# A change to a kernel

A Trainium2 kernel in raw Bass. Each change is traced through the code before it is run; then its result is given, and at the end why.

## The inputs

From the reference program:

~~~python
kernel_name = 'mk_decoder_preln_d4_seqx_r8_66ca7a'
~~~

The reference program's inputs, by name, type and shape:

~~~text
x: float32 [1, 1024, 128]
ctx_1024: float32 [1, 6404, 128]
mask_SxS_bc0: bool [1024, 1024]
mask_BxSxS2_if1: int32 [1, 1024, 6404]
mask_BxS2_bk0: bool [1, 6404]
mask_BxS2_if0: int32 [1, 6404]
L0_attn_Wq: float32 [128, 128]
L0_attn_Wk: float32 [32, 128]
L0_attn_Wv: float32 [32, 128]
L0_attn_Wp: float32 [128, 128]
L0_attn_q_gain: float32 [16]
L0_xattn_Wq: float32 [128, 128]
L0_xattn_Wk: float32 [128, 128]
L0_xattn_Wv: float32 [128, 128]
L0_xattn_hist_W: float32 [128, 256]
L0_xattn_hist_b: float32 [256]
L0_xattn_hist_ln_g: float32 [256]
L0_xattn_hist_ln_b: float32 [256]
L0_xattn_ctx_W1: float32 [256, 64]
L0_xattn_ctx_b1: float32 [64]
L0_xattn_ctx_W2: float32 [64, 1]
L0_xattn_ctx_b2: float32 [1]
L0_xattn_kg_W1: float32 [256, 128]
L0_xattn_kg_b1: float32 [128]
L0_xattn_kg_ln_g: float32 [128]
L0_xattn_kg_ln_b: float32 [128]
L0_xattn_kg_W2: float32 [128, 144]
L0_xattn_kg_b2: float32 [144]
L0_xattn_proj_W: float32 [128, 128]
L0_xattn_proj_b: float32 [128]
L0_ffn_Wg: float32 [128, 8]
L0_ffn_W1: float32 [8, 128, 256]
L0_ffn_W2: float32 [8, 256, 128]
L1_attn_time_decay: float32 [128]
L1_attn_time_first: float32 [128]
L1_attn_time_mix_k: float32 [1, 1, 128]
L1_attn_time_mix_v: float32 [1, 1, 128]
L1_attn_time_mix_r: float32 [1, 1, 128]
L1_attn_W_key: float32 [128, 128]
L1_attn_W_value: float32 [128, 128]
L1_attn_W_receptance: float32 [128, 128]
L1_attn_W_output: float32 [128, 128]
L1_xattn_Wq: float32 [128, 128]
L1_xattn_Wk: float32 [128, 128]
L1_xattn_Wv: float32 [128, 128]
L1_xattn_Wo: float32 [128, 128]
L1_xattn_bo: float32 [128]
L1_ffn_W1: float32 [128, 512]
L1_ffn_b1: float32 [512]
L1_ffn_W2: float32 [512, 128]
L1_ffn_b2: float32 [128]
L2_attn_w_qkv: float32 [384, 128]
L2_attn_w_out: float32 [128, 128]
L2_attn_b_out: float32 [128]
L2_attn_proj: float32 [8, 16, 128]
L2_xattn_q_w: float32 [128, 128]
L2_xattn_q_b: float32 [128]
L2_xattn_kv_w: float32 [128, 256]
L2_xattn_kv_b: float32 [256]
L2_xattn_proj_w: float32 [128, 128]
L2_xattn_proj_b: float32 [128]
L2_ffn_gate_w: bfloat16 [32, 128]
L2_ffn_bias: float32 [32]
L2_ffn_W1: bfloat16 [32, 128, 64]
L2_ffn_W3: bfloat16 [32, 128, 64]
L2_ffn_W2: bfloat16 [32, 64, 128]
L2_ffn_sw1: bfloat16 [64, 128]
L2_ffn_sw3: bfloat16 [64, 128]
L2_ffn_sw2: bfloat16 [128, 64]
L3_attn_Wq: float32 [4, 128, 128]
L3_attn_Wk: float32 [4, 128, 128]
L3_attn_Wv: float32 [4, 128, 128]
L3_attn_Wg: float32 [4, 128, 128]
L3_attn_Wo: float32 [4, 128, 128]
L3_attn_W1: float32 [4, 128, 256]
L3_attn_W2: float32 [4, 256, 128]
L3_attn_ln_scale: float32 [128]
L3_attn_ln_bias: float32 [128]
L3_attn_gn_scale: float32 [4, 128]
L3_attn_gn_bias: float32 [4, 128]
L3_xattn_Wk: float32 [128, 128]
L3_xattn_bk: float32 [128]
L3_xattn_Wv: float32 [128, 128]
L3_xattn_bv: float32 [128]
L3_xattn_Wq: float32 [128, 128]
L3_xattn_bq: float32 [128]
L3_xattn_Woff: float32 [80, 128]
L3_xattn_boff: float32 [80]
L3_xattn_Wo: float32 [128, 128]
L3_xattn_bo: float32 [128]
L3_ffn_W1: float32 [8, 128, 512]
L3_ffn_b1: float32 [8, 512]
L3_ffn_W2: float32 [8, 512, 128]
L3_ffn_b2: float32 [8, 128]
~~~

## The kernel

This version passes the check below. Parts that the changes do not touch are left out, as marked.

~~~python
from contextlib import ExitStack
import concourse.bass as bass
from concourse import mybir
P = 128
T = 1024
NT = T // P
D = 128
H = 16
HD = D // H
S = 6404
KT = (S + P - 1) // P
SP = KT * P
BANK = 512
# ... lines 14 to 16 left out
AX = mybir.AxisListType
# ... lines 18 to 32 left out
class Stage:
# ... lines 34 to 42 left out
    def sb(self, name, shape, dt=F32):
        return self.ctx.enter_context(self.nc.sbuf_tensor(self.unique(name), shape, dt))
    def sem(self, name):
        sem = self.nc.alloc_semaphore(self.unique(name))
        Stage.used.append(sem)
# ... lines 48 to 68 left out
    def sb(self, name, shape, dt=F32):
        return self.ctx.enter_context(self.nc.sbuf_tensor(name, shape, dt))
# ... lines 71 to 75 left out
def setup(k, need):
# ... lines 77 to 81 left out
    with Stage(nc) as s:
# ... lines 83 to 89 left out
        pieces = []
# ... lines 91 to 111 left out
        def _(dve):
# ... lines 113 to 115 left out
            nc.vector.tensor_scalar(k.lower[:], k.ident[:], LOWER, None, ALU.mult).then_inc(zeroed, 1)
# ... lines 117 to 139 left out
        both = s.sb("both", [P, NT, 2])
# ... lines 141 to 204 left out
def row(k, name, n, at=0):
    return k.dram[name][at:at + n].partition_broadcast(P)
def project(k, srcT, tiles, w, n, dst, bias=None, act=None):
    nc = k.nc
    per = BANK // n
# ... lines 210 to 355 left out
def choice_ffn(k):
    nc, dr = k.nc, k.dram
    E, F = 8, 256
# ... lines 359 to 542 left out
        same = s.sb("same", [P, P])
# ... lines 544 to 586 left out
            sums = g.sem("sums")
# ... lines 588 to 652 left out
def routed_ffn(k):
    nc, dr = k.nc, k.dram
    E, F, TOP = 32, 64, 4
    PLACES = 2 * (2 * 256) * TOP // E
    PAIRS = E // 2
    with Stage(nc) as s:
# ... lines 659 to 663 left out
        with Stage(nc) as g:
            raw = g.sb("raw", [P, 3, E * F], BF16)
            before = g.sb("before", [P, P])
# ... lines 667 to 672 left out
            keys = g.sb("keys", [P, NT, E])
# ... lines 674 to 743 left out
        with Stage(nc) as g:
# ... lines 745 to 755 left out
            def _(pe):
# ... lines 757 to 770 left out
                def down_product(q):
                    pe.wait_ge(hid_ready, q + 1)
                    for t in range(NT):
                        m = P if q < PAIRS else F
                        w = wc[:, q, :] if q < PAIRS else k.wT["L2_ffn_sw2"][:]
                        last = nc.tensor.matmul(k.ps[:, 6 + t // 4, (t % 4) * P:(t % 4 + 1) * P],
                                                hid[0:m, q % 2, t * P:(t + 1) * P], w, start=(q == 0 and t % 4 == 0), stop=(q == PAIRS),
                                                skip_group_check=True)
# ... lines 779 to 812 left out
ONE = PARTS * HD
SHIFT = ONE + 1
ROWS = SHIFT + 3
SLOT = 64
# ... lines 817 to 820 left out
PAIRS = H // 2
def attend(k, tiles, q, keys, values, out, key_mask=None, mask8=None, causal=False):
# ... lines 823 to 826 left out
    NC, NG = len(chunks), len(kgroups)
    def span(t, c):
        lo, hi = chunks[c]
# ... lines 830 to 842 left out
    def items_of(p, par):
        first, last = isinstance(p, int) and p == 0, isinstance(p, int) and p == PAIRS - 1
# ... lines 845 to 858 left out
    with Stage(nc) as s:
        kstack = s.sb("kstack", [P, tiles, 2, SLOT], BF16)
        qstack = s.sb("qstack", [P, 2, NT, 2, SLOT], BF16)
        kturned = s.sb("kturned", [P, 2, n_keys], BF16)
        qturned = s.sb("qturned", [P, 2, T], BF16)
        vstack = s.sb("vstack", [P, 2, tiles, 2, HD + 1])
        left = s.sb("left", [P, max(tiles, NT), 2, HD])
        probs = s.sb("probs", [P, 4, T])
        maxima = s.sb("maxima", [P, 2 * NT, NC])
# ... lines 868 to 870 left out
        sums = s.sb("sums", [P, BANK])
# ... lines 872 to 880 left out
        ring_free = s.sem("ring_free")
        dve_order = s.sem("dve_order")
        shift_ready = s.sem("shift_ready")
        scores_filled = s.sem("scores_filled")
# ... lines 885 to 888 left out
        def ring(j):
            return 5 + j % 3
# ... lines 891 to 893 left out
        def split(e, o, src, stack, first, second, third, last_step=None):
# ... lines 895 to 916 left out
        def _(pool):
            pool.wait_ge(cleared, N_CLEAR)
            def value_stack(pp, par):
                src = values[:, :, 16 * pp:16 * pp + 16].rearrange("p t (a d) -> p t a d", a=2)
                nc.gpsimd.tensor_copy(vstack[:, par, :, :, 0:HD], src).then_inc(values_ready, 1)
# ... lines 922 to 934 left out
        def _(pe):
            def ring_item(item, pp, par, base, j):
                bank = ring(j)
                pe.wait_ge(ring_free, base + max(j - 2, 0)) if not (isinstance(base, int) and base + max(j - 2, 0) == 0) else None
# ... lines 939 to 951 left out
                elif item[0] == "chunk":
                    _, a, t, c = item
                    if (a, t, c) == (0, 0, 0):
                        pe.wait_ge(ring_free, base + j)
                    lo, hi = span(t, c)
                    rows = slice(a * SLOT, a * SLOT + SHIFT)
# ... lines 958 to 964 left out
            def scores(p, par, n):
# ... lines 966 to 968 left out
                rows = slice(a * SLOT, a * SLOT + ROWS)
                for b in range(2):
# ... lines 971 to 973 left out
                    masked = [] if mask8 is None else [t - 4 * b] if causal else range(4)
                    masked = [m for m in masked if 0 <= m < 4]
# ... lines 976 to 982 left out
                last.then_inc(scores_filled, 1)
            def weigh(p, par, t):
# ... lines 985 to 989 left out
                for a in range(2):
                    for b in range(2):
                        at = 32 * (2 * a + b)
# ... lines 993 to 1001 left out
            def phase(p, par):
# ... lines 1003 to 1006 left out
                at, third = 0, 0
                def some_items():
# ... lines 1009 to 1013 left out
                    at = upto
                for t in range(tiles):
# ... lines 1016 to 1025 left out
                    if not more and not last_phase:
                        pe.wait_ge(ring_free, base + len(items))
# ... lines 1028 to 1030 left out
            pe.wait_ge(ring_free, G)
# ... lines 1032 to 1036 left out
        def _(act):
            def phase(p, par):
                first = isinstance(p, int) and p == 0
                for n in range(2 * tiles):
                    act.wait_ge(scores_filled, 2 * tiles * p + n + 1)
# ... lines 1042 to 1044 left out
                    nc.scalar.activation(probs[:, (2 * tiles * par + n) % 4, q0:], score_buffer(n)[:, q0:], ACT.Exp,
                                         scale=(1.0 if mask8 is None else 1.0 / STEP8)).then_inc(probs_ready, 1)
# ... lines 1047 to 1053 left out
        def _(dve):
            def ring_item(o, item, pp, par, base, j):
# ... lines 1056 to 1063 left out
                elif item[0] == "chunk":
                    _, a, t, c = item
                    lo, hi = span(t, c)
# ... lines 1067 to 1069 left out
                    else:
                        if j >= 4:
                            dve.wait_ge(ring_free, base + j - 3)
                        last = nc.vector.tensor_tensor_reduce(junk[:, j % 4, 0:hi - lo], k.ps[:, bank, 0:hi - lo],
                                                              mask8[:, t, lo:hi].bitcast(mybir.dt.uint8), 1.0, -3.0e38,
# ... lines 1075 to 1084 left out
                last.then_inc(ring_free, 1)
                if item == prepare[-2]:
                    dve.wait_ge(ring_free, base + j + 1)
                    place_shift(o, par)
            def place_shift(o, par):
                o.step(nc.vector.tensor_reduce(shift[:], maxima[:], AX.X, ALU.max, negate=True))
                if mask8 is not None:
# ... lines 1092 to 1096 left out
                parts = [qstack[:, par, :, :, SHIFT + i].rearrange("p t a -> p a t") for i in range(3)]
                whole = shift[:].rearrange("p (a t) -> p a t", a=2)
                rest = shift_left[:].rearrange("p (a t) -> p a t", a=2)
                o.step(nc.vector.tensor_copy(parts[0], whole))
                o.step(nc.vector.tensor_tensor(rest, whole, parts[0], ALU.subtract))
                o.step(nc.vector.tensor_copy(parts[1], rest))
                o.step(nc.vector.tensor_tensor(rest, rest, parts[1], ALU.subtract))
                nc.vector.tensor_copy(parts[2], rest).then_inc(shift_ready, 1)
            nc.vector.memset(kstack[:], 0.0).then_inc(cleared, 1)
            nc.vector.memset(qstack[:], 0.0).then_inc(cleared, 1)
            nc.vector.memset(vstack[:], 1.0).then_inc(cleared, 1)
            nc.vector.memset(sums[:], 0.0).then_inc(cleared, 1)
            dve.wait_ge(cleared, 4)
            nc.vector.memset(kstack[:, :, :, SHIFT:ROWS], 1.0).then_inc(cleared, 1)
            nc.vector.memset(qstack[:, :, :, :, ONE:ONE + 1], 1.0).then_inc(cleared, 1)
            if key_mask is not None:
# ... lines 1113 to 1115 left out
            if causal:
                nc.vector.memset(maxima[:], -3.0e38).then_inc(no_maxima, 1)
# ... lines 1118 to 1129 left out
            phases(dve, phase, mask8 is not None)
            p = PAIRS - 1
            ring_item(InOrder(dve, dve_order, before(p, PREP, 2) + 2), ("sums",), p, 1, before(p, G, 1) + 1, 0)
def context_turned(k, s):
# ... lines 1134 to 1137 left out
    with Stage(nc) as g:
        rows = g.sb("rows", [P, KT, D])
# ... lines 1140 to 1146 left out
        def _(sp):
            sp.wait_ge(zeroed, 1)
            sp.dma_start(rows[0:rest, full, :], k.dram["ctx_1024"][0, full * P:S]).then_inc(loaded[3], 16)
            for i in range(3):
                sp.dma_start(rows[:, cuts[i]:cuts[i + 1], :],
                             k.dram["ctx_1024"][0, cuts[i] * P:cuts[i + 1] * P].rearrange("(t p) d -> p t d", p=P)).then_inc(loaded[i], 16)
        @block.tensor
        def _(pe):
            for i, ts in enumerate(groups):
# ... lines 1156 to 1162 left out
                for j, t in enumerate(ts):
                    last = nc.tensor.transpose(k.ps[:, i % NBANK, j * P:(j + 1) * P], rows[:, t, :], k.ident[:])
                last.then_inc(turned, 1)
        @block.vector
        def _(dve):
            nc.vector.memset(rows[:, full, :], 0.0).then_inc(zeroed, 1)
# ... lines 1169 to 1189 left out
def context_sides(k, ctxT, wk, wv, bk, bv):
    nc = k.nc
    groups = [range(a, min(a + 4, KT)) for a in range(0, KT, 4)]
    with Stage(nc) as s:
        whole = s.sb("whole", [P, 3, BANK])
        rest = s.sb("rest", [P, 3, BANK])
        parts = s.sb("parts", [P, 3, 3, BANK], BF16)
# ... lines 1197 to 1223 left out
        def _(act):
            for g, ts in enumerate(groups):
# ... lines 1226 to 1230 left out
                nc.scalar.activation(whole[:, g % 3, 0:n], k.ps[:, g % 3, 0:n], ACT.Identity,
                                     bias=0.0 if bk is None else bk).then_inc(whole_ready, 1)
                nc.scalar.activation(parts[:, g % 3, 0, 0:n], k.ps[:, g % 3, 0:n], ACT.Identity,
                                     bias=0.0 if bk is None else bk).then_inc(high_ready, 1)
        @block.vector
        def _(dve):
            dve.wait_ge(ones_set, 1)
            for g, ts in enumerate(groups):
# ... lines 1239 to 1243 left out
                nc.vector.tensor_tensor(rest[:, g % 3, 0:n], whole[:, g % 3, 0:n], parts[:, g % 3, 0, 0:n], ALU.subtract).then_inc(rest_ready, 1)
                dve.wait_ge(rest_ready, g + 1)
                nc.vector.tensor_copy(parts[:, g % 3, 1, 0:n], rest[:, g % 3, 0:n]).then_inc(mid_ready, 1)
# ... lines 1247 to 1249 left out
                if bv is None:
# ... lines 1251 to 1255 left out
        def _(pool):
            nc.gpsimd.memset(vall[:, :, :, HD:HD + 1], 1.0).then_inc(ones_set, 1)
            for g, ts in enumerate(groups):
                n = len(ts) * P
                pool.wait_ge(mid_ready, g + 1)
                nc.gpsimd.tensor_tensor(rest[:, g % 3, 0:n], rest[:, g % 3, 0:n], parts[:, g % 3, 1, 0:n], ALU.subtract).then_inc(rest_done, 1)
                pool.wait_ge(rest_done, g + 1)
                nc.gpsimd.tensor_copy(parts[:, g % 3, 2, 0:n], rest[:, g % 3, 0:n]).then_inc(low_ready, 1)
        @block.sync
        def _(sp):
            for g, ts in enumerate(groups):
                n = len(ts) * P
                sp.wait_ge(low_ready, g + 1)
                sp.dma_start(k.keys_dram[:, :, ts[0] * P:ts[0] * P + n].rearrange("j p t -> p j t"),
                             parts[:, g % 3, :, 0:n]).then_inc(parts_stored[g % 3], 16)
            sp.wait_ge(values_kept, len(groups))
            sp.dma_start(k.values_dram.rearrange("p h t d -> p (h t d)"), vall[:].rearrange("p h t d -> p (h t d)")).then_inc(values_stored, 16)
# ... lines 1273 to 1275 left out
def end_row(k, masked):
    nc, dr = k.nc, k.dram
    full, rest = S // P, S % P
    with Stage(nc) as s:
# ... lines 1280 to 1288 left out
        def _(dve):
            nc.vector.memset(lost[:], 0).then_inc(zeroed, 1)
            dve.wait_ge(zeroed, 1)
            dve.wait_ge(loaded, 48 if masked is not None else 16)
            nc.vector.scalar_tensor_tensor(out=ends16[:], in0=lost[:], scalar=MINUS_INF, in1=ends[:], op0=ALU.mult, op1=ALU.min).then_inc(done, 1)
        @block.sync
        def _(sp):
            sp.dma_start(ends[:], dr["c_end_rows"]).then_inc(loaded, 16)
            if masked is not None:
                sp.wait_ge(zeroed, 1)
                sp.dma_start(lost[0:full, :], masked[0, 0:full * P].rearrange("(t n) -> t n", n=P)).then_inc(loaded, 16)
                sp.dma_start(lost[full:KT, 0:rest], masked[0:1, full * P:S]).then_inc(loaded, 16)
            sp.wait_ge(done, 1)
            sp.dma_start(k.ends_dram, ends16[:]).then_inc(stored, 16)
            sp.wait_ge(stored, 16)
HALVES = 2 * PAIRS
# ... lines 1305 to 1315 stand in the diff
        if h + 1 < HALVES:
            queue[h] += ([("queries", (h + 1) // 2)] if h % 2 else []) + [("piece", h + 1, i) for i in range(LEAD)]
        queue[h].append(("shifted", h))
    out = list(queue[0])
    late = {}
    for h in range(HALVES):
        for i in range(WEIGHS):
            late.setdefault(h * KT + min(2 * i + lag, KT - 2 + lag), []).append(("weigh", h, i))
        late.setdefault((h + 1) * KT + lag + 2, []).append(("sums", h))
    for h in range(HALVES):
        spread = queue[h + 1] if h + 1 < HALVES else []
        for t in range(KT):
            cut = [-(-len(spread) * (3 * t + j) // (3 * KT)) for j in range(4)]
            if masked:
                out += [("score", h, t, 0), ("score", h, t, 1)] + spread[cut[0]:cut[2]]
            else:
                out += [("score", h, t, 0)] + spread[cut[0]:cut[1]] + [("score", h, t, 1)] + spread[cut[1]:cut[2]]
            out += late.pop(h * KT + t, []) + spread[cut[2]:cut[3]]
    for u in sorted(late):
        out += late[u]
# ... lines 1336 to 1344 stand in the diff
            ring_at[e] = len(ring_at)
    with Stage(nc) as s:
        kturned = s.sb("kturned", [P, 2, SP], BF16)
        qstack = s.sb("qstack", [P, 2, NT, 2, SLOT], BF16)
        qturned = s.sb("qturned", [P, 2, T], BF16)
# ... lines 1350 to 1356 stand in the diff
        inverse = s.sb("inverse", [P, 4, 2])
        junk = s.sb("junk", [P, 2, 2 * BANK], BF16)
        fold = s.sb("fold", [P, 2 * (HD + 1)])
        cleared = s.sem("cleared")
        fold_loaded = s.sem("fold_loaded")
        ends_loaded = s.sem("ends_loaded")
        keys_loaded = [s.sem(f"keys_loaded{i}") for i in range(2)]
        values_loaded = [s.sem(f"values_loaded{i}") for i in range(2)]
# ... lines 1365 to 1367 left out
        ring_free = [s.sem(f"ring_free{i}") for i in range(2)]
        dve_order = s.sem("dve_order")
        shift_ready = s.sem("shift_ready")
        scores_filled = s.sem("scores_filled")
# ... lines 1372 to 1375 left out
        def ring(e):
            return k.ps[:, 4 + 2 * (ring_at[e] % 2):6 + 2 * (ring_at[e] % 2), :].rearrange("p a b -> p (a b)")
        def ring_wait(eng, e):
            if ring_at[e] >= 2:
                eng.wait_ge(ring_free[ring_at[e] % 2], ring_at[e] // 2)
# ... lines 1381 to 1383 left out
        def _(sp):
            sp.dma_start(fold[:], k.dram["c_fold"]).then_inc(fold_loaded, 16)
            sp.wait_ge(cleared, 5)
            for p in range(PAIRS):
                par = p % 2
                if p >= 2:
                    sp.wait_ge(weighed, WEIGHS * (2 * p - 2))
                for a in range(2):
                    row0 = 16 * p + 8 * a
                    for slot, part in enumerate((0, 0, 0, 1, 1, 2)):
                        at = a * SLOT + slot * HD
                        sp.dma_start(kturned[at:at + HD, par, :], k.keys_dram[part, row0:row0 + HD, :]).then_inc(keys_loaded[par], 16)
# ... lines 1396 to 1403 stand in the diff
            def stack(p):
                par = p % 2
                if p >= 2:
                    pool.wait_ge(ring_filled, ring_at["shifted", 2 * p - 3] + 1)
                src = q[:, :, 16 * p:16 * p + 16].rearrange("p t (a d) -> p t a d", a=2)
                def slot(i):
# ... lines 1410 to 1419 left out
            pool.wait_ge(cleared, 5)
            for p in range(PAIRS):
                stack(p)
        @block.tensor
        def _(pe):
            def piece(e):
# ... lines 1426 to 1443 stand in the diff
                p = e[1]
                pe.wait_ge(stack_ready, p + 1)
                ring_wait(pe, e)
                for t in range(NT):
                    last = nc.tensor.transpose(ring(e)[:, 0:BANK].bitcast(BF16)[:, t * P:(t + 1) * P],
                                               qstack[:, p % 2, t].rearrange("p a r -> p (a r)"), k.ident16[:])
                last.then_inc(ring_filled, 1)
            def shifted(e):
# ... lines 1452 to 1455 left out
                for m in range(4):
                    last = nc.tensor.transpose(ring(e)[:, 0:BANK].bitcast(BF16)[:, m * P:(m + 1) * P],
                                               qstack[:, p % 2, 4 * b + m].rearrange("p a r -> p (a r)"), k.ident16[:])
                last.then_inc(ring_filled, 1)
            def score(e):
                _, h, t, a = e
                p, b = divmod(h, 2)
                par, v = p % 2, 2 * (h * KT + t) + a
                if maskT is not None and a == 0:
# ... lines 1465 to 1486 stand in the diff
                for t in ts:
                    for a in range(2):
                        at = 32 * (2 * a + t % 2)
                        last = nc.tensor.matmul(k.ps[at:at + HD + 1, 3, :], vstack[:, p % 2, a, t, :],
                                                probs[:, (h * KT + t) % slots, a, :],
                                                start=(t < 2), stop=(t >= KT - 2), skip_group_check=True)
                last.then_inc(weighed, 1)
            def add_up(e):
# ... lines 1495 to 1498 left out
                for m in range(4):
                    last = nc.tensor.matmul(ring(e)[:, m * 32:m * 32 + 2 * (HD + 1)], sums[:, h % 2, m * P:(m + 1) * P], fold[:],
# ... lines 1501 to 1503 left out
            for e in steps:
# ... lines 1505 to 1517 left out
        def _(act):
            for e in steps:
                if e[0] == "score":
                    _, h, t, a = e
                    u = h * KT + t
                    act.wait_ge(scores_filled, 2 * u + a + 1)
                    if a == 0 and u >= slots:
                        act.wait_ge(weighed, weighs_with(u - slots))
                    nc.scalar.activation(probs[:, u % slots, a, :], k.ps[:, (2 * u + a) % 3, :], ACT.Exp,
                                         scale=(1.0 if maskT is None else 1.0 / STEP8)).then_inc(probs_ready, 1)
                elif e[0] == "queries":
                    act.wait_ge(ring_filled, ring_at[e] + 1)
                    nc.scalar.copy(qturned[:, e[1] % 2, :], ring(e)[:, 0:BANK].bitcast(BF16)).then_inc(ring_free[ring_at[e] % 2], 1)
                elif e[0] == "shifted":
                    p, b = divmod(e[1], 2)
                    act.wait_ge(ring_filled, ring_at[e] + 1)
                    nc.scalar.copy(qturned[:, p % 2, b * BANK:(b + 1) * BANK],
                                   ring(e)[:, 0:BANK].bitcast(BF16)[:, 0:BANK]).then_inc(ring_free[ring_at[e] % 2], 1)
                elif e[0] == "weigh" and e[2] == WEIGHS - 1:
                    h = e[1]
                    act.wait_ge(weighed, WEIGHS * (h + 1))
                    if h >= 2:
                        act.wait_ge(ring_filled, ring_at["sums", h - 2] + 1)
                    nc.scalar.copy(sums[:, h % 2, :], k.ps[:, 3, :]).then_inc(sums_taken, 1)
        @block.vector
        def _(dve):
            o = InOrder(dve, dve_order)
# ... lines 1545 to 1558 stand in the diff
                                                   ALU.subtract, ALU.max, dst).then_inc(ring_free[at % 2], 1)
                if i == len(half) - 1:
                    for x in (at - 1, at):
                        dve.wait_ge(ring_free[x % 2], x // 2 + 1)
                    place_shift(h)
            def place_shift(h):
                p, b = divmod(h, 2)
                o.step(nc.vector.tensor_reduce(shift[:], maxima[:, b], AX.X, ALU.max, negate=True))
                parts = [qstack[:, p % 2, 4 * b:4 * b + 4, :, SHIFT + i].rearrange("p t a -> p a t") for i in range(3)]
                whole = shift[:].rearrange("p (a t) -> p a t", a=2)
                rest = shift_left[:].rearrange("p (a t) -> p a t", a=2)
                o.step(nc.vector.tensor_copy(parts[0], whole))
                o.step(nc.vector.tensor_tensor(rest, whole, parts[0], ALU.subtract))
                o.step(nc.vector.tensor_copy(parts[1], rest))
                o.step(nc.vector.tensor_tensor(rest, rest, parts[1], ALU.subtract))
                nc.vector.tensor_copy(parts[2], rest).then_inc(shift_ready, 1)
            def finish(e):
                p, b = divmod(e[1], 2)
                dve.wait_ge(ring_filled, ring_at[e] + 1)
                if e[1]:
                    before = ring_at["sums", e[1] - 1]
                    dve.wait_ge(ring_free[before % 2], before // 2 + 1)
                acc = ring(e)[:, 0:P].rearrange("p (m r) -> p m r", m=4)[:, :, 0:2 * (HD + 1)].rearrange("p m (a r) -> p m a r", a=2)
                o.step(nc.vector.reciprocal(inverse[:], acc[:, :, :, HD]))
                nc.vector.tensor_tensor(out[:, 4 * b:4 * b + 4, 16 * p:16 * p + 16].rearrange("p m (a d) -> p m a d", a=2),
                                        acc[:, :, :, 0:HD], bc(inverse[:], [P, 4, 2, HD]), ALU.mult).then_inc(ring_free[ring_at[e] % 2], 1)
            nc.vector.memset(kturned[:], 1.0).then_inc(cleared, 1)
            nc.vector.memset(qstack[:], 0.0).then_inc(cleared, 1)
            nc.vector.memset(maxima[:], -3.0e38).then_inc(cleared, 1)
# ... lines 1588 to 1590 left out
            for e in steps:
# ... lines 1592 to 1595 left out
def masked_attention(k):
    nc, dr = k.nc, k.dram
    with Stage(nc) as s:
# ... lines 1599 to 1645 left out
        maskT = s.sb("maskT", [P, KT, T], FP8)
        mask_turned(k, mask8, maskT)
        cross(k, q, out, mask8, maskT)
        turn(k, out, outT)
        project_add(k, outT, k.wT["L1_xattn_Wo"][:], bo[:])
def mask_turned(k, mask8, maskT):
    nc = k.nc
    groups = [(t, range(a, min(a + 4, KT))) for t in range(NT) for a in range(0, KT, 4)]
    with Stage(nc) as s:
# ... lines 1655 to 1658 left out
        def place(i):
            t, cs = groups[i]
            return (maskT[:, cs[0]:cs[-1] + 1, t * P:(t + 1) * P],
# ... lines 1662 to 1706 left out
def quantise(k, src, dstT, scale):
    nc = k.nc
    with Stage(nc) as s:
# ... lines 1710 to 1717 left out
        def _(dve):
            o = InOrder(dve, order)
            o.step(nc.vector.tensor_reduce(scale[:], src[:], AX.X, ALU.max, apply_absolute_value=True))
# ... lines 1721 to 1735 left out
def ternary_attention(k):
# ... lines 1737 to 1741 left out
    with Stage(nc) as s:
# ... lines 1743 to 1750 left out
        keys = s.sb("keys", [P, NT, D])
        values = s.sb("values", [P, NT, D])
        out = s.sb("out", [P, NT, D])
        with Stage(nc) as g:
            rows = g.sb("rows", [P, 4, D])
# ... lines 1756 to 1758 left out
            normalise(k, loads=[(rows[0:r, i, :], dr["L0_attn_" + n]) for i, (n, r) in enumerate(names)] +
# ... lines 1760 to 1768 left out
            def _(dve):
# ... lines 1770 to 1778 left out
                for i, (n, r) in enumerate(names):
                    last = nc.vector.tensor_reduce(total[0:r, i:i + 1], rows[0:r, i, :], AX.X, ALU.add, apply_absolute_value=True)
# ... lines 1781 to 1787 left out
                for i, (n, r) in enumerate(names):
                    w = rows[0:r, i, :]
# ... lines 1790 to 1798 left out
            def _(pe):
# ... lines 1800 to 1802 left out
                at = 0
# ... lines 1804 to 1808 left out
        with Stage(nc) as g:
# ... lines 1810 to 1831 left out
            def _(dve):
# ... lines 1833 to 1850 left out
                for src, heads, at, fac in ((q[:], H, 0, var[:, :, 0:H]), (kk, KVH, D, var[:, :, H:H + KVH])):
                    src4 = src.rearrange("p t (h d) -> p t h d", d=HD)
                    dst4 = turn1[:, :, at:at + heads * HD].rearrange("p t (h d) -> p t h d", d=HD)
                    half = HD // 2
# ... lines 1855 to 1871 left out
        attend(k, NT, q, keys, values, out, None, mask8, causal=True)
# ... lines 1873 to 1891 left out
def context_kernels(k, kern, beside):
    nc, dr = k.nc, k.dram
    C, F = 2 * D, 64
    n = "L0_xattn_"
    with Stage(nc) as s:
        hist_w = s.sb("hist_w", [P, C])
        rows = s.sb("rows", [P, 3, C])
# ... lines 1899 to 1916 left out
        with Stage(nc) as g:
# ... lines 1918 to 1934 left out
            parts = [range(a, min(a + 8, KT)) for a in range(0, KT, 8)]
# ... lines 1936 to 1949 left out
            def _(dve):
# ... lines 1951 to 1956 left out
                for i, ts in enumerate(pairs):
                    dve.wait_ge(product, i + 1)
                    n = len(ts)
                    nc.vector.tensor_tensor(eh[:, ts[0]:ts[0] + n, :], k.ps[:, i % NBANK, 0:n * C].rearrange("p (t c) -> p t c", c=C),
                                            mid(rows[:, 0, :], n), ALU.add).then_inc(centred, 1)
# ... lines 1962 to 1965 left out
                for i, ts in enumerate(parts):
# ... lines 1967 to 1971 left out
                    nc.vector.tensor_tensor(part, part, mid(rows[:, 2, :], len(ts)), ALU.add).then_inc(shifted, 1)
# ... lines 1973 to 1986 left out
        with Stage(nc) as g:
# ... lines 1988 to 1999 left out
            def _(pe):
# ... lines 2001 to 2007 left out
                def narrow(i):
                    lo, hi = chunks[i]
# ... lines 2010 to 2024 left out
            def _(act):
                for i, (lo, hi) in enumerate(chunks):
# ... lines 2027 to 2029 left out
                    nc.scalar.activation(hid[:, i % 2, 0:hi - lo], k.ps[0:F, 4 + i % 3, 0:hi - lo], ACT.Gelu, bias=b1[:, 0:1]).then_inc(hid_ready, 1)
# ... lines 2031 to 2039 left out
        with Stage(nc) as g:
# ... lines 2041 to 2058 left out
            def _(dve):
                o = InOrder(dve, order)
                nc.vector.tensor_reduce(top[:, 0:1], weight[:], AX.X, ALU.max).then_inc(to_pe, 1)
                dve.wait_ge(from_pe, 1)
                nc.vector.tensor_reduce(lane[:, 0:1], k.ps[0:1, 0, 0:P], AX.X, ALU.max, negate=True).then_inc(to_pe, 1)
# ... lines 2064 to 2130 left out
ROWS_IN, ROWS_OUT = 32, 30
WINDOW = 4 * ROWS_OUT
# ... lines 2133 to 2136 left out
def convolved_attention(k):
    nc, dr = k.nc, k.dram
    n = "L0_xattn_"
    with Stage(nc) as s:
# ... lines 2141 to 2156 left out
        with Stage(nc) as g:
# ... lines 2158 to 2177 left out
            def _(dve):
                o = InOrder(dve, order)
                for i, (src, parts) in enumerate(((qT, qparts), (kT, kparts))):
# ... lines 2181 to 2197 left out
                    nc.vector.tensor_copy(parts[:, 2], src[:]).then_inc(split, 1)
# ... lines 2199 to 2209 left out
        def load_stacks(sp):
            for i, (stack, wide, use) in enumerate(((qstack, QW, (0, 1, 2, 0, 1, 0)), (kstack, T, (0, 0, 0, 1, 1, 2)))):
                sp.wait_ge(stored[i], 16)
                for slot, part in enumerate(use):
                    for odd in range(2):
                        first = 64 * odd + slot * HD
# ... lines 2216 to 2220 left out
        with Stage(nc) as g:
# ... lines 2222 to 2230 left out
            def _(dve):
                dve.wait_ge(turned, 1)
                for i in range(WINDOWS):
                    rows = min(WINDOW, T - i * WINDOW)
# ... lines 2235 to 2241 left out
def planes(k, qstack, kstack, v, kern, shifts, out, loaded):
# ... lines 2243 to 2246 left out
    with Stage(nc) as s:
# ... lines 2248 to 2263 left out
        masked = s.sem("masked")
# ... lines 2265 to 2285 left out
        def _(sp):
            sp.wait_ge(cleared, 4)
            for win in range(WINDOWS):
                par = win % 2
                if win >= 2:
                    sp.wait_ge(mixed_kept, 2 * kept_before[4 * (win - 1)])
                    sp.wait_ge(masked, 16 * (win - 1))
                at = win * WINDOW
                for j in range(4):
                    if win < WINDOWS - 1:
                        sp.dma_start(lose[32 * j:32 * j + 32, par], rows_of(at, [[T, 32], [ROWS_OUT * T, 4]])).then_inc(masks_loaded[par], 16)
                    else:
                        sp.dma_start(lose[32 * j:32 * j + 32, par, 0:2], rows_of(at, [[T, 32], [ROWS_OUT * T, 2]])).then_inc(masks_loaded[par], 16)
                        sp.dma_start(lose[32 * j:32 * j + 4, par, 2], rows_of(at + 2 * ROWS_OUT, [[T, 4]])).then_inc(masks_loaded[par], 16)
                for i in range(blocks_of(win)):
                    first = max(at + ROWS_OUT * i - 1, 0)
                    skip = first - (at + ROWS_OUT * i - 1)
                    n = min(32 - skip, T - first)
                    sp.dma_start(keep[32 * i + skip:32 * i + skip + n, par, :], rows_of(first, [[T, n]])).then_inc(masks_loaded[par], 16)
        def score_at(pe, u, i):
# ... lines 2306 to 2308 left out
            if n:
                pe.wait_ge(masked, n)
# ... lines 2311 to 2316 left out
        def _(pe):
            def mix(u, b, cs):
                win, g = divmod(u, 4)
                if 0 in cs:
                    if b == 0:
                        pe.wait_ge(masked, 4 * u + 4)
# ... lines 2323 to 2326 left out
                for c in cs:
                    for i in range(blocks_of(win)):
                        for j in range(4):
                            last = nc.tensor.matmul(k.ps[32 * j:32 * j + 32, i, :], bands[32 * i:32 * i + 32, 4 * g + j, c, :],
                                                    plane[32 * i:32 * i + 32, u % 2, j, b * BANK + c:b * BANK + c + BANK],
                                                    start=(c == 0), stop=(c == 2), skip_group_check=True)
# ... lines 2333 to 2345 left out
            def weigh(u, ts):
# ... lines 2347 to 2351 left out
                for t in ts:
                    for j in range(4):
                        last = nc.tensor.matmul(k.ps[32 * j:32 * j + HD + 1, 7, 0:P], v[:, t, 4 * (u % 4) + j, :],
                                                powerT[:, u % 2, t, j].rearrange("p i r -> p (i r)"),
                                                start=(t == 0), stop=(t == NT - 1), skip_group_check=True)
# ... lines 2357 to 2451 left out
        def _(dve):
            o = InOrder(dve, order)
            def keep_some(u, i):
# ... lines 2455 to 2461 left out
                nc.vector.scalar_tensor_tensor(out=plane[:, u % 2, 2 * pair:2 * pair + 2, b * BANK + 1:(b + 1) * BANK + 1],
                                               in0=mid(keep[:, win % 2, b * BANK:(b + 1) * BANK], 2), scalar=0.0,
                                               in1=k.ps[:, 4:6, :], op0=ALU.is_equal, op1=ALU.mult).then_inc(masked, 1)
# ... lines 2465 to 2473 left out
            def place_top(u):
                n = blocks_of(u // 4)
                dve.wait_ge(mixed_kept, 2 * kept_before[u + 1])
                o.step(nc.vector.tensor_reduce(bias[:, u % 2, 0, 0:n], top[:, u % 2, 0:n, :], AX.X, ALU.max, negate=True))
# ... lines 2478 to 2518 left out
class Tally:
    def __init__(self):
        self.at = {}
    def add(self, *name):
        assert name not in self.at
        self.at[name] = len(self.at) + 1
    def __call__(self, *name):
        return self.at[name]
CHUNK = 2
CHUNKS_OF_T = NT // CHUNK
LAYERS, RH, RW, RF = 4, 8, 16, 256
HASHED, HASH_F = 8, 512
NEAR = 5
# ... lines 2532 to 2543 stand in the diff
        if kind == "chain":
            by_dve.add("var", n)
            by_act.add("dev", n)
            for i in range(LAYERS):
                for e in ("var1", "h1", "hT1", "rot", "qv", "state", "prod0", "prod1", "var2", "y", "yT", "var3", "h2", "hT2"):
                    by_dve.add(e, n, i)
# ... lines 2550 to 2574 left out
def last_layer(k, out):
# ... lines 2576 to 2580 left out
    steps = last_steps()
    lines_of = k.table_dram.rearrange("r (h c) -> (r h) c", h=H)
    with Stage(nc) as s:
# ... lines 2584 to 2635 left out
        X = s.sb("X", [P, CHUNK, D])
# ... lines 2637 to 2639 left out
        both = s.sb("both", [P, CHUNK, 2])
# ... lines 2641 to 2690 left out
        same = s.sb("same", [P, HASHED])
# ... lines 2692 to 2722 left out
        def _(pe):
# ... lines 2724 to 2727 left out
            def chain(c):
                for i in range(LAYERS):
# ... lines 2730 to 2750 left out
                    for j in range(CHUNK):
                        for g in range(4):
                            rows = slice(32 * g, 32 * g + 32)
                            last = nc.tensor.matmul(k.ps[:, 1 + g, j * W:(j + 1) * W], kqT[rows, j * P:(j + 1) * P],
                                                    qv[rows, :, j * P:(j + 1) * P], start=True, stop=True)
                    last.then_inc(tensor_done, 1)
                    pe.wait_ge(vector_done, by_dve("state", c, i))
                    for j in range(CHUNK):
                        acc = k.ps[:, 0, W + j * P:W + (j + 1) * P]
                        nc.tensor.matmul(acc, kqT[:, W + j * P:W + (j + 1) * P], state[:, i, slot(c, j), :], start=True, stop=False,
                                         skip_group_check=True)
                        pe.wait_ge(vector_done, by_dve(f"prod{j}", c, i))
                        for h in range(RH):
                            last = nc.tensor.matmul(acc[:, h * RW:(h + 1) * RW], prod[:, j, h * P:(h + 1) * P],
                                                    vs[:, j, h * RW:(h + 1) * RW], start=False, stop=True, skip_group_check=True)
# ... lines 2766 to 2795 left out
            def post(t):
# ... lines 2797 to 2832 left out
        def _(act):
            def root(dst, src, at):
                act.wait_ge(vector_done, at)
                nc.scalar.activation(dst[:], src[:], ACT.Sqrt).then_inc(scalar_done, 1)
            def chain(c):
# ... lines 2838 to 2851 left out
            def post(t):
# ... lines 2853 to 2870 left out
        def _(dve):
            o = InOrder(dve, order)
            def centre(src, dst, stats, both, var, dev, inv, at, width):
# ... lines 2874 to 2877 left out
                dve.wait_ge(scalar_done, at)
# ... lines 2879 to 2936 left out
            def chain(c):
# ... lines 2938 to 2970 left out
            def post(t):
# ... lines 2972 to 2991 left out
                nc.vector.tensor_reduce(attended[:].rearrange("p (h d) -> p h d", h=H),
                                        weighted[:].rearrange("p (h j) d -> p h d j", h=H), AX.X, ALU.add).then_inc(vector_done, 1)
# ... lines 2994 to 3027 left out
            nc.vector.tensor_reduce(few[:, 0:1], free[:], AX.X, ALU.add).then_inc(counted, 1)
# ... lines 3029 to 3055 left out
def deformable_lines(k, loads, first_mask, last_mask, loaded):
# ... lines 3057 to 3059 left out
    with Stage(nc) as g:
# ... lines 3061 to 3079 left out
        with Stage(nc) as f:
# ... lines 3081 to 3112 left out
            def _(sp):
# ... lines 3114 to 3119 left out
                half = zero[:, 0:H * LINE // 2].rearrange("p (h r) -> p h r", h=H)
# ... lines 3121 to 3127 left out
def build(nc, dram, out, need=SUBLAYERS):
    k = Core(nc, dram)
    Stage.names = {}
    with k.ctx:
# ... lines 3132 to 3136 left out
        k.lower = k.sb("lower", [P, P], BF16)
        k.iota = k.sb("iota", [P, P])
        k.ones = k.sb("ones", [P, P])
        k.ps = k.ctx.enter_context(nc.psum_tensor("ps", [P, NBANK, BANK], F32))
        k.table_dram = nc.dram_tensor("table", (SP, H * 4 * HD), F32, kind="Internal").ap()
        k.parts_dram = nc.dram_tensor("parts", (2, 3, P, WINDOWS * 4 * ROWS_IN), BF16, kind="Internal").ap()
        k.keys_dram = nc.dram_tensor("keys_parts", (3, P, SP), BF16, kind="Internal").ap()
        k.values_dram = nc.dram_tensor("values_heads", (P, H, KT, HD + 1), F32, kind="Internal").ap()
# ... lines 3145 to 3167 left out
        both = np.stack([np.cos(ang), np.sin(ang)]).astype(f)
# ... lines 3169 to 3203 left out
~~~

## The check

Each version is built for the chip and then run in the instruction-level simulator with its race detector on. The run must end, and the outputs must be finite and agree with the reference within bounds. A version can fail by a data race, a semaphore race, a deadlock, NaN or inf, wrong values, a read of memory that it has not written, or a refusal by the build. The simulator fills memory that was never written with NaN and refuses most reads of bytes that still belong to an earlier tile.

## Change 1, to the kernel above

~~~diff
--- before.py
+++ after.py
@@ -1305,11 +1305,13 @@
 CHUNKS = [(a, min(a + BANK, SP)) for a in range(0, SP, BANK)]
 LEAD = 3
 WEIGHS = KT // 2 + 1
-def pieces():
-    todo = [[(m, c, min(2, len(CHUNKS) - c)) for m in range(4) for c in range(0, len(CHUNKS), 2)] for a in range(2)]
-    return [(a,) + todo[a][i] for i in range(len(todo[0])) for a in (1, 0)]
-def programme(lag, masked):
-    n = len(pieces())
+def pieces(by_pairs):
+    if by_pairs:
+        return [(m, ((1, c, BANK), (0, c, 0))) for m in range(4) for c in range(len(CHUNKS))]
+    two = [(m, c) for m in range(4) for c in range(0, len(CHUNKS), 2)]
+    return [(m, tuple((a, c + j, j * BANK) for j in range(min(2, len(CHUNKS) - c)))) for m, c in two for a in (1, 0)]
+def programme(lag, masked, by_pairs):
+    n = len(pieces(by_pairs))
     queue = [[("queries", 0)] + [("piece", 0, i) for i in range(n)] + [("piece", 1, i) for i in range(LEAD)] + [("shifted", 0)]]
     for h in range(1, HALVES):
         queue.append([("piece", h, i) for i in range(LEAD, n)])
@@ -1336,9 +1338,10 @@
     return out
 def cross(k, q, out, mask8=None, maskT=None):
     nc = k.nc
-    half = pieces()
+    by_pairs = maskT is None
+    half = pieces(by_pairs)
     slots = 6 if maskT is not None else 8
-    steps = programme(3, maskT is not None)
+    steps = programme(3, maskT is not None, by_pairs)
     ring_at = {}
     for e in steps:
         if e[0] in ("piece", "queries", "shifted", "sums"):
@@ -1350,7 +1353,7 @@
         vstack = s.sb("vstack", [P, 2, 2, KT, HD + 1])
         left = s.sb("left", [P, NT, 2, HD])
         probs = s.sb("probs", [P, slots, 2, BANK])
-        maxima = s.sb("maxima", [P, 2, 8, len(CHUNKS) // 2 + 1])
+        maxima = s.sb("maxima", [P, 2, 8, len(CHUNKS)])
         shift = s.sb("shift", [P, 8])
         shift_left = s.sb("shift_left", [P, 8])
         sums = s.sb("sums", [P, 2, BANK])
@@ -1396,8 +1399,15 @@
                     if p < 2:
                         sp.dma_start(kturned[a * SLOT + ONE:a * SLOT + ONE + 1, par, :].rearrange("p (t n) -> p t n", n=P),
                                      k.ends_dram.unsqueeze(0)).then_inc(ends_loaded, 16)
-                sp.dma_start(vstack[:, par].rearrange("p a t d -> p (a t d)"),
-                             k.values_dram[:, 2 * p:2 * p + 2].rearrange("p a t d -> p (a t d)")).then_inc(values_loaded[par], 16)
+                if maskT is None:
+                    sp.dma_start(vstack[:, par].rearrange("p a t d -> p (a t d)"),
+                                 k.values_dram[:, 2 * p:2 * p + 2].rearrange("p a t d -> p (a t d)")).then_inc(values_loaded[par], 16)
+                else:
+                    sp.dma_start(vstack[:, par, 0].rearrange("p t d -> p (t d)"),
+                                 k.values_dram[:, 2 * p].rearrange("p t d -> p (t d)")).then_inc(values_loaded[par], 16)
+                    for to in range(2):
+                        sp.dma_start(vstack[SLOT * to:SLOT * to + SLOT, par, 1].rearrange("p t d -> p (t d)"),
+                                     k.values_dram[SLOT - SLOT * to:2 * SLOT - SLOT * to, 2 * p + 1].rearrange("p t d -> p (t d)")).then_inc(values_loaded[par], 16)
         @block.gpsimd
         def _(pool):
             o = InOrder(pool, pool_order)
@@ -1426,18 +1436,18 @@
                 _, h, i = e
                 p, b = divmod(h, 2)
                 par = p % 2
-                a, m, c, n = half[i]
+                m, parts = half[i]
                 if b == 0 and i == 0:
                     pe.wait_ge(keys_loaded[par], 192 * (p // 2 + 1))
                     if p == 0:
                         pe.wait_ge(ends_loaded, 64)
                     pe.wait_ge(ring_free[ring_at["queries", p] % 2], ring_at["queries", p] // 2 + 1)
                 ring_wait(pe, e)
-                rows = slice(a * SLOT, a * SLOT + SHIFT)
                 t = 4 * b + m
-                for j in range(n):
-                    lo, hi = CHUNKS[c + j]
-                    last = nc.tensor.matmul(ring(e)[:, j * BANK:j * BANK + hi - lo], qturned[rows, par, t * P:(t + 1) * P],
+                for a, c, at in parts:
+                    rows = slice(a * SLOT, a * SLOT + SHIFT)
+                    lo, hi = CHUNKS[c]
+                    last = nc.tensor.matmul(ring(e)[:, at:at + hi - lo], qturned[rows, par, t * P:(t + 1) * P],
                                             kturned[rows, par, lo:hi], start=True, stop=True)
                 last.then_inc(ring_filled, 1)
             def queries(e):
@@ -1465,22 +1475,33 @@
                     for j in range(2):
                         if v + j >= 3:
                             pe.wait_ge(probs_ready, v + j - 2)
-                        nc.tensor.matmul(k.ps[:, (v + j) % 3, :], k.lower[:], maskT[:, t, b * BANK:(b + 1) * BANK],
-                                         start=True, stop=False, skip_group_check=True)
+                        for i in range(2):
+                            keys = slice(SLOT * i, SLOT * i + SLOT)
+                            to = SLOT * (i ^ j)
+                            nc.tensor.matmul(k.ps[to:to + SLOT, (v + j) % 3, :], k.lower[keys, keys], maskT[keys, t, b * BANK:(b + 1) * BANK],
+                                             start=True, stop=False, skip_group_check=True)
                 if (t, a) == (0, 0):
                     pe.wait_ge(ring_free[ring_at["shifted", h] % 2], ring_at["shifted", h] // 2 + 1)
                 if maskT is None and v >= 3:
                     pe.wait_ge(probs_ready, v - 2)
                 rows = slice(a * SLOT, a * SLOT + ROWS)
-                nc.tensor.matmul(k.ps[:, v % 3, :], kturned[rows, par, t * P:(t + 1) * P],
-                                 qturned[rows, par, b * BANK:(b + 1) * BANK], start=maskT is None, stop=True,
-                                 skip_group_check=True).then_inc(scores_filled, 1)
+                if maskT is None or a == 0:
+                    last = nc.tensor.matmul(k.ps[:, v % 3, :], kturned[rows, par, t * P:(t + 1) * P],
+                                            qturned[rows, par, b * BANK:(b + 1) * BANK], start=maskT is None, stop=True,
+                                            skip_group_check=True)
+                else:
+                    for to in range(2):
+                        first = t * P + SLOT - SLOT * to
+                        last = nc.tensor.matmul(k.ps[SLOT * to:SLOT * to + SLOT, v % 3, :], kturned[rows, par, first:first + SLOT],
+                                                qturned[rows, par, b * BANK:(b + 1) * BANK], start=False, stop=True,
+                                                skip_group_check=True)
+                last.then_inc(scores_filled, 1)
             def weigh(e):
                 _, h, i = e
                 p = h // 2
                 ts = range(2 * i, min(2 * i + 2, KT))
                 if i == 0:
-                    pe.wait_ge(values_loaded[p % 2], 16 * (p // 2 + 1))
+                    pe.wait_ge(values_loaded[p % 2], (16 if maskT is None else 48) * (p // 2 + 1))
                     if h:
                         pe.wait_ge(sums_taken, h)
                 pe.wait_ge(probs_ready, 2 * (h * KT + ts[-1]) + 2)
@@ -1545,14 +1566,17 @@
             def piece(e):
                 _, h, i = e
                 b = h % 2
-                a, m, c, n = half[i]
-                lo, size = CHUNKS[c][0], CHUNKS[c + n - 1][1] - CHUNKS[c][0]
+                m, parts = half[i]
+                a, c, _ = parts[0]
+                lo, size = CHUNKS[c][0], CHUNKS[parts[-1][1]][1] - CHUNKS[c][0]
                 at = ring_at[e]
                 dve.wait_ge(ring_filled, at + 1)
-                dst = maxima[:, b, 4 * a + m, c // 2:c // 2 + 1]
-                if maskT is None:
-                    nc.vector.tensor_reduce(dst, ring(e)[:, 0:size], AX.X, ALU.max).then_inc(ring_free[at % 2], 1)
+                if by_pairs:
+                    dst = maxima[:, b, :, c].rearrange("p (a m) -> p a m", a=2)[:, :, m]
+                    nc.vector.tensor_reduce(dst, ring(e).rearrange("p (a n) -> p a n", a=2)[:, :, 0:size], AX.X,
+                                            ALU.max).then_inc(ring_free[at % 2], 1)
                 else:
+                    dst = maxima[:, b, 4 * a + m, c // 2:c // 2 + 1]
                     ring_wait(dve, e)
                     nc.vector.tensor_tensor_reduce(junk[:, at % 2, 0:size], ring(e)[:, 0:size],
                                                    mask8[:, 4 * b + m, lo:lo + size].bitcast(mybir.dt.uint8), 1.0, -3.0e38,
@@ -2532,12 +2556,8 @@
 HN = H * NEAR
 LINE = 4 * HD
 def last_steps():
-    steps = [("chain", 0), ("chain", 1)]
-    for c in range(CHUNKS_OF_T):
-        if 2 <= c + 1 < CHUNKS_OF_T:
-            steps.append(("chain", c + 1))
-        steps += [("post", t) for t in range(CHUNK * c, CHUNK * c + CHUNK)]
-    return steps
+    steps = [("chain", c) for c in range(CHUNKS_OF_T - 1)] + [("post", t) for t in range(CHUNK)]
+    return steps + [("chain", CHUNKS_OF_T - 1)] + [("post", t) for t in range(CHUNK, NT)]
 def last_tallies():
     by_pe, by_act, by_dve = Tally(), Tally(), Tally()
     for kind, n in last_steps():
~~~

### Trace

**Step 1. The hunks.**
- `pieces`/`programme`: a piece becomes `(m, parts)`. Unmasked, it holds both heads of one chunk; masked, one head of two chunks.
- `cross`: `by_pairs = maskT is None`.
- `maxima`: last dimension 7 → 13.
- SP: masked `vstack` load split into three DMAs on `values_loaded[par]`, head 1 with partition halves swapped.
- PE `piece`: loops over `parts` into the ring banks 4–7.
- PE `score`: the mask matmul becomes two 64×64 matmuls per bank (banks 0–2); the masked head-1 score becomes two matmuls.
- PE `weigh`: masked wait becomes 48 per load.
- DVE `piece`: one reduce over both ring banks when `by_pairs`.
- `last_steps`: chains and posts reordered.

**Step 2. Constants and piece counts.** S = 6404, KT = 51, SP = 6528. `CHUNKS` has 13 entries, the last (6144, 6528), 384 wide. Unmasked n = 4·13 = 52. Masked n = 4·7·2 = 56, in the order (m, c) outer and a = 1, 0 inner, as the old `pieces()` gave. For c = 12 the tuple has one part, `(a, 12, 0)`. `ring_at` is built from `steps`, so every ring wait follows the new count.

**Step 3. Unmasked PE piece.** `ring(e)` is two banks, 1024 columns. Part `(1, c, BANK)` uses rows 64..113 and writes columns 512.., the second bank. Part `(0, c, 0)` uses rows 0..49 and writes the first bank. Do two row tiles meet in one bank? Inside a piece they write different banks. The next piece uses the other ring slot, and the one after is held by `ring_wait(pe, e)`. `last.then_inc(ring_filled, 1)` sits on the final matmul, and the Trainium skill, "PSUM — Partial Sum Buffer", states that matmuls start and complete in program order, so one increment covers both.

**Step 4. Unmasked DVE reduce.** `parts[0]` and `parts[-1]` share c, so size is 512, or 384 for c = 12. The input is `[P, 2, size]`, with a = 0 at column 0 and a = 1 at column 512, matching step 3. Only written columns are read. `dst` is `maxima[:, b, :, c]` viewed as (a m) and indexed at m, which gives rows m and 4 + m, the old `4 * a + m`. It is one PSUM input on DVE with an SBUF output. All 13 columns get written per half. In the masked case columns 0..6 are written and 7..12 keep `memset(maxima[:], -3.0e38)`, which the max in `place_shift` ignores. `if i == len(half) - 1` waits on the last two ring items, which covers both slots.

**Step 5. Value loads.** Masked: three DMAs of 16 each give 48 per pair. For p = 0, 1 the wait is 48; p = 2, 3 wait 96; p = 7 waits 192. Can a later load fill the count early? Loads for p ≥ 2 sit behind `sp.wait_ge(weighed, WEIGHS * (2 * p - 2))`, after pair p − 2 has passed its own wait, so each threshold equals everything issued on that semaphore. Sources: to = 0 reads partitions 64:128 into 0:64; to = 1 reads 0:64 into 64:128. All 128 partitions are written.

**Step 6. Masked values, by hand.** For j = 0: i = 0 → to 0, i = 1 → to 64, so mask key r lands on partition r. For j = 1: i = 0 → to 64, i = 1 → to 0, halves swapped. Head-1 score: to = 0 has `first = t*128 + 64`, keys 64..127 onto partitions 0..63; to = 1 has keys 0..63 onto 64..127. Mask, scores and `vstack[:, par, 1]` all carry the same swap, and `weigh` contracts over partitions. `k.lower` is `ident * LOWER`, diagonal, so `k.lower[keys, keys]` is the same scaled identity. At t = 50, first + 64 ≤ 6528. Each `start=True` clears written-bits only on the two quadrants it writes, so the two halves of a bank leave each other's bits alone, and the `start=False` score accumulates.

**Step 7. Banks of the new mask matmuls.** Take a score with a = 0, banks A = v % 3 and B = (v + 1) % 3. PE issues, in order:
1. rows 0:64 → A, partitions 0:64
2. rows 64:128 → A, partitions 64:128
3. rows 0:64 → B, partitions 64:128 (after `probs_ready`, an ACT semaphore)
4. rows 64:128 → B, partitions 0:64
5. head 0 score, rows 0..51 → A, partitions 0:128
6. head 1, rows 64..115 → B, 0:64
7. head 1, rows 64..115 → B, 64:128

Do different row tiles write one bank × quadrant without a semaphore between them? Pairs 1–2 and 3–4 share a bank from different row tiles, on different quadrants. Pair 2–5 is closer: matmul 2 comes from rows 64:128 and writes A quadrants 2 and 3; matmul 5 comes from rows 0..51 and writes all four quadrants of A. Pair 3–7 is the mirror: rows 0:64 and rows 64..115 both write B quadrants 2 and 3. Formerly the mask matmul used all 128 rows, so the score following it occupied overlapping rows. Now the row ranges are disjoint.

The Trainium skill, "PSUM — Partial Sum Buffer", quotes the vendor that different row tiles cannot access one bank at the same time and that software must synchronise them; it records the collision error for two row tiles writing one bank × quadrant. Program order of start and completion does not exclude overlap in time.

What waits lie between 2 and 5? `pe.wait_ge(probs_ready, v + j - 2)` for j = 1 counts the ACT read of score v − 2, unrelated to matmul 2, and is absent at v = 0. The `ring_free` wait occurs only at `(t, a) == (0, 0)` and counts an ACT copy. No mask matmul carries an increment. At h = 0, t = 1 (v = 2, A = 2, B = 0) only the `probs_ready` wait at 1 lies in between. Between 3 and 7 there is no wait unless t = 0: the masked programme issues `("score", h, t, 0), ("score", h, t, 1)` adjacently, and the a = 1 path has none. Intervening matmuls 3, 4 (or 4, 5, 6) separate the pairs, and no wait that orders them. Pairs 1–2 and 3–4 are directly adjacent in one bank. This is an unordered bank conflict across row tiles on every masked key tile.

**Step 8. Score counts.** One `scores_filled` increment per score remains, so ACT's `2 * u + a + 1` holds. Output start partitions 0 and 64 and operand starts 0 and 64 are multiples of 32, as tile positions require.

**Step 9. `last_steps`.** CHUNKS_OF_T = 4. Old: chain 0, 1, post 0, 1, chain 2, post 2, 3, chain 3, post 4–7. New: chain 0, 1, 2, post 0, 1, chain 3, post 2–7. Chain 2 now precedes posts 0 and 1, and chain 3 precedes posts 2 and 3. The tallies are rebuilt from `last_steps()`. Whether a chain overwrites a buffer that a pending post reads is decided in lines left out.

**Step 10. Weighing.** Counts, indices and values close in steps 2 to 6 and 8. Step 9 is undecided. The finding is step 7: the mask matmuls now come from half the rows and share banks, and for pairs 2–5 and 3–7 quadrants, with matmuls from the other half, with no semaphore. It arises at the first masked score in `masked_attention`, ahead of the last layer. The pairs with disjoint quadrants alone might be tolerated, and the same-quadrant pairs have matmuls between them, so some doubt remains. The forecast is a PSUM bank conflict reported as a data race.

Verdict before the run: it fails with a data race (chance of passing: 36 in 100).

### Result

The version failed with a data race.

~~~text
PsumBankConflict: PSUM bank conflict (core 0): PE WRITE(ps) and the earlier PE WRITE(ps) both use PSUM bank 1, partitions 64-95, and nothing orders them: the earlier instruction is PE instruction #8204 and engine PE is only synchronized with PE instructions through #8201. PSUM collision: two Tensor Engine matmuls from different row tiles (stationary operands at SBUF partitions 0 and 64, tiling mode 64x64) write the same PSUM bank quadrant (partitions 64-127 and 64-127) without ordering. The PE array runs different row tiles of one tiling mode concurrently; on trn2 this is NRT error 1004 (PSUM_COLLISION) at 4 or more fp32 columns per matmul and silently wrong sums at 1-2 columns.
Prior Instruction I-16789 :  PE Matmult out=[dt.float32@ps_set+262656:[[4096, 64], [1, 512]]] in=[dt.float8e5@maskT_1_set:[[52224, 64], [1, 512]], dt.bfloat16@lower_set:[[128, 64], [1, 64]]] start_tensor_calc=True stop_tensor_calc=False tile_size=(64, 64) tile_position=(0, 64) 
Current Instruction I-16794 :  PE Matmult out=[dt.float32@ps_set+262656:[[4096, 64], [1, 512]]] in=[dt.bfloat16@qturned_2_set+131072:[[2048, 52], [1, 512]], dt.bfloat16@kturned_2_set+835584:[[13056, 52], [1, 64]]] start_tensor_calc=False stop_tensor_calc=True tile_size=(64, 64) tile_position=(64, 64)  update:S[scores_filled_2]++1
~~~

## Trying a fix

Step 7 found this as pair 3–7, here at v = 0, where B is bank 1. I-16789 is matmul 3, position (0, 64); I-16794 is matmul 7, position (64, 64). A repair must let PE wait for completed mask matmuls before the scores.

~~~diff
--- before.py
+++ after.py
@@ -1364,4 +1364,5 @@
         fold_loaded = s.sem("fold_loaded")
         ends_loaded = s.sem("ends_loaded")
+        mask_placed = s.sem("mask_placed")
         keys_loaded = [s.sem(f"keys_loaded{i}") for i in range(2)]
         values_loaded = [s.sem(f"values_loaded{i}") for i in range(2)]
@@ -1479,6 +1480,8 @@
                             keys = slice(SLOT * i, SLOT * i + SLOT)
                             to = SLOT * (i ^ j)
-                            nc.tensor.matmul(k.ps[to:to + SLOT, (v + j) % 3, :], k.lower[keys, keys], maskT[keys, t, b * BANK:(b + 1) * BANK],
-                                             start=True, stop=False, skip_group_check=True)
+                            last = nc.tensor.matmul(k.ps[to:to + SLOT, (v + j) % 3, :], k.lower[keys, keys], maskT[keys, t, b * BANK:(b + 1) * BANK],
+                                                    start=True, stop=False, skip_group_check=True)
+                    last.then_inc(mask_placed, 1)
+                    pe.wait_ge(mask_placed, h * KT + t + 1)
                 if (t, a) == (0, 0):
                     pe.wait_ge(ring_free[ring_at["shifted", h] % 2], ring_at["shifted", h] // 2 + 1)
~~~

The fourth mask matmul completes last and adds one per key tile, so the wait for h * KT + t + 1 orders all four before both heads' scores, covering pairs 2–5 and 3–7. It counts only issued work, so it cannot deadlock; the next increment follows the wait. One semaphore more is needed. The main doubt is what the first fault may have hidden: the new order in last_steps, whose buffers are in left-out lines. Chance of passing: 77 in 100.

The patched version passed the check.

The run confirms that one increment on the fourth mask matmul orders the conflicting writes for the check; the patched version was not run on a chip. The patch cures the fault. It also holds head 0's score, though the reported pair needs only matmul 7 to wait for matmul 3. The cause's "must let PE wait for completed mask matmuls before the scores" is too strong: waiting for matmul 3 directly before matmul 7 would also order the reported pair.

## Why change 1 failed

The Trainium skill, "PSUM — Partial Sum Buffer", gives the rule: different row tiles of one tiling mode that write one bank × quadrant need synchronisation, and they raise error 1004 at four or more fp32 columns. These write 512; the version was not run on a chip. Before the change the mask matmul spanned all 128 rows, including the score's, so a mask matmul and the score added to it were never on disjoint row tiles.

The trace in hindsight. Step 7 decided it, with its pair 3–7. Step 3 is off by one in its row ranges: the message shows 52 rows, so `ROWS` = 52 and `SHIFT` = 49, and the piece matmuls use rows 64..112 and 0..48, not 64..113 and 0..49; its conclusion stands.

The result settles the doubt of step 10: for the check, intervening matmuls do not count as ordering. Pairs 1–2, 3–4 and 2–5 come earlier in issue order and were not the ones reported. The likely reasons are disjoint quadrants for the first two and, for 2–5, a score with 128 output columns in another tiling mode. The patched version still has pairs 1–2 and 3–4 with no wait on the first matmul of either pair, and passes, so the check accepts disjoint quadrants there; it orders pair 2–5 by its wait. The vendor's sentence quoted in step 7 is wider, since it names the whole bank, and the run in the simulator does not show what a chip does with pairs 1–2 and 3–4. Step 9 rested on left-out lines; the patched version keeps the new `last_steps`, so the check does not object to that order.

To carry over. When a full-array matmul is split into 64×64 tiles, list each tile's stationary start partition, bank and output quadrants. For the check, any two tiles of one tiling mode with different row starts and the same bank × quadrant need a wait or an explicit drain that orders them, whatever matmuls are issued in between.
